# A change to a kernel

A Trainium2 kernel in Tile for eight cores. Each change is traced through the code before it is run; then its result is given, and at the end why.

## The inputs

From the reference program:

~~~python
kernel_name = 'mk_flamingo_gated_d1_seqx_r4_ba1ed9'
~~~

The reference program's inputs, by name, type and shape, before any split over the cores:

~~~text
x: bfloat16 [4, 512, 512]
fside_BxS2xS2_0: bfloat16 [4, 512, 512]
ctx_1024: bfloat16 [4, 512, 256]
g_xattn: bfloat16 [1]
g_ffn: bfloat16 [1]
L0_ffn_gate_w: bfloat16 [16, 512]
L0_ffn_gate_b: bfloat16 [16]
L0_ffn_w1_shared: bfloat16 [512, 352]
L0_ffn_w2_shared: bfloat16 [352, 512]
L0_ffn_w3_shared: bfloat16 [512, 352]
L0_ffn_w1_routed: bfloat16 [16, 512, 352]
L0_ffn_w2_routed: bfloat16 [16, 352, 512]
L0_ffn_w3_routed: bfloat16 [16, 512, 352]
~~~

## The kernel

This version passes the check below.

~~~python
from concourse import mybir
import concourse.bass as bass
from concourse.masks import make_identity
F32 = mybir.dt.float32
BF16 = mybir.dt.bfloat16
FP16 = mybir.dt.float16
I16 = mybir.dt.int16
I32 = mybir.dt.int32
ALU = mybir.AluOpType
ACTF = mybir.ActivationFunctionType
AX = mybir.AxisListType
EPSQ = 1e-6
QMAX = 127.0
RND = 1536.0
NRES = 9
def input_shard_spec():
    ab = ("core_a", "core_b")
    return {
        "x": (ab, None, None),
        "fside_BxS2xS2_0": (ab, None, None),
        "ctx_1024": (ab, None, None),
    }
def rsqrt_newton(nc, pool, x, shape, tag, iters=3):
    i = pool.tile(shape, I32, name=f"{tag}_i")
    y = pool.tile(shape, F32, name=f"{tag}_y")
    u = pool.tile(shape, F32, name=f"{tag}_u")
    nc.vector.tensor_scalar(i[:], x.bitcast(I32), 1, None, ALU.arith_shift_right)
    nc.vector.tensor_scalar(y[:].bitcast(I32), i[:], -1.0, 1597463007.0, ALU.mult, ALU.add)
    for _ in range(iters):
        nc.vector.scalar_tensor_tensor(u[:], y[:], -0.5, y[:], ALU.mult, ALU.mult)
        nc.vector.tensor_tensor(u[:], u[:], x, ALU.mult)
        nc.vector.scalar_tensor_tensor(y[:], u[:], 1.5, y[:], ALU.add, ALU.mult)
    return y
def kernel(tc, ins, outs):
    nc = tc.nc
    V, S, G, T, SP = nc.vector, nc.scalar, nc.gpsimd, nc.tensor, nc.sync
    out = outs[0]
    x, guw, dw = ins["x"], ins["fside_BxS2xS2_0"], ins["ctx_1024"]
    NE, H = 16, 352
    CH = [(0, 128), (128, 128), (256, 96)]
    half = nc.vector.partition_id() % 2
    with (
        tc.sbuf_pool(name="const", bufs=1) as cp,
        tc.sbuf_pool(name="wts", bufs=1) as wp,
        tc.sbuf_pool(name="keep", bufs=1) as kp,
    ):
        xb = kp.tile([128, 4, 512], BF16, name="xb")
        wg = kp.tile([128, 4, 512], BF16, name="wg")
        wd = kp.tile([128, 4, 256], BF16, name="wd")
        for h, q in enumerate((SP, S)):
            q.dma_start(xb[:, 2 * h:2 * h + 2, :], x[0, h * 256:(h + 1) * 256, :].rearrange("(p j) d -> p j d", j=2))
        SP.dma_start(wg[:], guw[0].rearrange("(j p) d -> p j d", p=128))
        S.dma_start(wd[:], dw[0].rearrange("(j p) d -> p j d", p=128))
        gcol = cp.tile([128, 2], BF16, name="gcol")
        SP.dma_start(gcol[:, 0:1], ins["g_xattn"][None, :].to_broadcast([128, 1]))
        SP.dma_start(gcol[:, 1:2], ins["g_ffn"][None, :].to_broadcast([128, 1]))
        gwr = cp.tile([16, 512], BF16, name="gwr")
        SP.dma_start(gwr[:], ins["L0_ffn_gate_w"][:, :])
        gb = cp.tile([128, 16], BF16, name="gb")
        SP.dma_start(gb[:], ins["L0_ffn_gate_b"][None, :].to_broadcast([128, 16]))
        W1, W3, W2 = [], [], []
        def load_expert(pool, e):
            if e == 0:
                s1, s3, s2 = (ins[f"L0_ffn_w{i}_shared"][:, :] for i in (1, 3, 2))
            else:
                s1, s3, s2 = (ins[f"L0_ffn_w{i}_routed"][e - 1] for i in (1, 3, 2))
            w1 = pool.tile([128, 4, H], BF16, name=f"w1_{e}")
            w3 = pool.tile([128, 4, H], BF16, name=f"w3_{e}")
            w2 = pool.tile([128, 3, 512], BF16, name=f"w2_{e}")
            SP.dma_start(w1[:], s1.rearrange("(k p) h -> p k h", p=128))
            SP.dma_start(w3[:], s3.rearrange("(k p) h -> p k h", p=128))
            SP.dma_start(w2[:, 0:2, :], s2[0:256, :].rearrange("(k p) d -> p k d", p=128))
            SP.dma_start(w2[0:96, 2, :], s2[256:352, :])
            W1.append(w1)
            W3.append(w3)
            W2.append(w2)
        for e in range(NRES):
            load_expert(wp, e)
        idf = cp.tile([128, 128], F32, name="idf")
        make_identity(nc, idf[:])
        idb = cp.tile([128, 128], BF16, name="idb")
        idh = cp.tile([128, 128], FP16, name="idh")
        G.tensor_copy(idh[:], idf[:])
        G.tensor_copy(idb[:], idf[:])
        sel = cp.tile([16, 16, 128], BF16, name="sel")
        G.tensor_copy(sel[:], idb[0:16, 0:16].unsqueeze(2).to_broadcast([16, 16, 128]))
        hlf = cp.tile([128, 4], F32, name="hlf")
        G.memset(hlf[:, 0:2], 0.5)
        G.memset(hlf[:, 2:4], -0.5)
        ones = cp.tile([128, 128], FP16, name="ones")
        G.memset(ones[:], 1.0)
        epsc = cp.tile([128, 1], F32, name="epsc")
        V.memset(epsc[:], 1e-5)
        tg = cp.tile([128, 2], F32, name="tg")
        x1 = kp.tile([128, 2, 512], F32, name="x1")
        x2 = kp.tile([128, 2, 512], BF16, name="x2")
        x2T = kp.tile([128, 4, 256], BF16, name="x2T")
        probsT = kp.tile([16, 256], BF16, name="probsT")
        with (
            tc.sbuf_pool(name="s1", bufs=1) as sp,
            tc.psum_pool(name="p1", bufs=1) as pp,
        ):
            def small(n, name, dt=F32):
                return sp.tile([128, n], dt, name=name)
            st = sp.tile([128, 4, 6], F32, name="st")
            mv = sp.tile([128, 4, 2], F32, name="mv")
            sd, rs = small(4, "sd"), small(4, "rs")
            xn = sp.tile([128, 4, 512], FP16, name="xn")
            xa = sp.tile([128, 4, 512], FP16, name="xa")
            wa = sp.tile([128, 4, 512], BF16, name="wa")
            wda = sp.tile([128, 4, 256], BF16, name="wda")
            xm2 = sp.tile([128, 2, 512], FP16, name="xm2")
            xm1 = sp.tile([128, 512], FP16, name="xm1")
            dum = small(1, "dum")
            S.activation(dum[:], epsc[:], ACTF.Sqrt)
            for h in range(2):
                hs = slice(2 * h, 2 * h + 2)
                for j in (2 * h, 2 * h + 1):
                    V.bn_stats(st[:, j, :], xb[:, j, :])
                for j in (2 * h, 2 * h + 1):
                    V.bn_aggr(mv[:, j, :], st[:, j, :])
                S.activation(sd[:, hs], mv[:, hs, 1], ACTF.Sqrt, bias=epsc[:])
                V.reciprocal(rs[:, hs], sd[:, hs])
                for j in (2 * h, 2 * h + 1):
                    V.tensor_scalar(xn[:, j, :], xb[:, j, :], mv[:, j, 0:1], rs[:, j:j + 1], ALU.subtract, ALU.mult)
                V.tensor_scalar(xa[:, hs, :].bitcast(I16), xn[:, hs, :].bitcast(I16), 0x7FFF, None, ALU.bitwise_and)
                V.tensor_tensor(xm2[:, h, :], xa[:, 2 * h, :], xa[:, 2 * h + 1, :], ALU.max)
            V.tensor_tensor(xm1[:], xm2[:, 0, :], xm2[:, 1, :], ALU.max)
            for j in range(4):
                S.activation(wa[:, j, :], wg[:, j, :], ACTF.Abs)
            S.activation(wda[:], wd[:], ACTF.Abs)
            wm2 = sp.tile([128, 2, 512], BF16, name="wm2")
            wm1 = sp.tile([128, 512], BF16, name="wm1")
            V.tensor_tensor(wm2[:], wa[:, 0:2, :], wa[:, 2:4, :], ALU.max)
            V.tensor_tensor(wm1[:], wm2[:, 0, :], wm2[:, 1, :], ALU.max)
            def col_amax_T(m, c, ident, tag):
                ps = pp.tile([128, c, 128], m.dtype, name="ca", tag="ca", bufs=2)
                for k in range(c):
                    T.transpose(ps[:, k, :], m[:, k * 128:(k + 1) * 128], ident)
                am = small(c, f"{tag}_am")
                V.tensor_reduce(am[:], ps[:], axis=AX.X, op=ALU.max)
                return am
            def inv_floor(am, c, tag):
                V.tensor_scalar(am[:], am[:], EPSQ, None, ALU.max)
                iv = small(c, f"{tag}_iv")
                V.reciprocal(iv[:], am[:])
                return iv
            awg = col_amax_T(wm1, 4, idb[:], "wg")
            awgi = inv_floor(awg, 4, "wg")
            axx = col_amax_T(xm1, 4, idh[:], "xx")
            def bcast(col, c, tag):
                ps = pp.tile([128, c * 128], F32, name=f"bc_{tag}", tag="bc", bufs=2)
                for k in range(c):
                    T.transpose(ps[:, k * 128:(k + 1) * 128], col[:, k:k + 1].to_broadcast([128, 128]), idf[:])
                return ps
            r1, s0, s1_, y1_ = (small(4, f"q1_{i}") for i in range(4))
            V.scalar_tensor_tensor(r1[:], axx[:], EPSQ, awgi[:], ALU.max, ALU.mult)
            S.activation(s0[:], r1[:], ACTF.Sqrt)
            V.tensor_scalar(s1_[:], s0[:], EPSQ, None, ALU.max)
            sbp = bcast(s1_, 4, "s1")
            V.reciprocal(y1_[:], s1_[:])
            ybp = bcast(y1_, 4, "y1")
            sb = sp.tile([128, 512], F32, name="sb")
            yb = sp.tile([128, 512], F32, name="yb")
            S.copy(sb[:], sbp[:])
            S.copy(yb[:], ybp[:])
            zc = small(1, "zc")
            V.tensor_scalar(zc[:], s0[:, 0:1], 0.0, None, ALU.min)
            S.activation(tg[:], gcol[:], ACTF.Tanh, bias=zc[:])
            def quant(js, n, src, srca, bsb, bps, mx, iv, dst, by_pool, tag):
                c = n // 128
                m = len(js)
                lo, hi = js[0], js[-1] + 1
                for j in js:
                    scr = sp.tile([128, n], BF16, name="scr", tag="scr", bufs=2)
                    V.tensor_tensor_reduce(scr[:], srca[:, j, :], bps, 1.0, 0.0, ALU.mult, ALU.max, accum_out=mx[:, j:j + 1])
                V.tensor_scalar(mx[:, lo:hi], mx[:, lo:hi], EPSQ, 1.0 / QMAX, ALU.max, ALU.mult)
                V.reciprocal(iv[:, lo:hi], mx[:, lo:hi])
                qi = sp.tile([128, m, n], I16, name="qi", tag="qi", bufs=2)
                q = sp.tile([128, m, n], BF16, name="q", tag="q", bufs=2)
                for i, j in enumerate(js):
                    if j in by_pool:
                        t = sp.tile([128, n], F32, name="t", tag="t", bufs=4)
                        G.tensor_tensor(t[:], src[:, j, :], bsb, ALU.mult)
                        S.mul(qi[:, i, :], t[:], iv[:, j:j + 1])
                    else:
                        V.scalar_tensor_tensor(qi[:, i, :], src[:, j, :], iv[:, j:j + 1], bps, ALU.mult, ALU.mult)
                V.tensor_scalar(q[:], qi[:], QMAX, -QMAX, ALU.min, ALU.max)
                ps = pp.tile([128, c, m * 128], BF16, name="qT", tag="qT", bufs=2)
                for i in range(m):
                    for k in range(c):
                        T.transpose(ps[:, k, i * 128:(i + 1) * 128], q[:, i, k * 128:(k + 1) * 128], idb[:])
                S.copy(dst, ps[:])
            wqT = sp.tile([128, 4, 512], BF16, name="wqT")
            xqT = sp.tile([128, 4, 512], BF16, name="xqT")
            wsc, wiv, xsc, xiv = (small(4, f"sc_{i}") for i in range(4))
            for js in ((0, 1), (2, 3)):
                quant(js, 512, wg, wa, sb[:], sbp[:], wsc, wiv, wqT[:, :, js[0] * 128:(js[1] + 1) * 128], (1, 2, 3), "w")
            for js in ((0, 1), (2, 3)):
                quant(js, 512, xn, xa, yb[:], ybp[:], xsc, xiv, xqT[:, :, js[0] * 128:(js[1] + 1) * 128], (1, 3), "x")
            wscp = bcast(wsc, 4, "wsc")
            wscb = sp.tile([128, 512], F32, name="wscb")
            S.copy(wscb[:], wscp[:])
            dm2 = sp.tile([128, 2, 256], BF16, name="dm2")
            dm1 = sp.tile([128, 256], BF16, name="dm1")
            V.tensor_tensor(dm2[:], wda[:, 0:2, :], wda[:, 2:4, :], ALU.max)
            V.tensor_tensor(dm1[:], dm2[:, 0, :], dm2[:, 1, :], ALU.max)
            awd = col_amax_T(dm1, 2, idb[:], "wd")
            awdi = inv_floor(awd, 2, "wd")
            gwT = sp.tile([128, 4, 16], FP16, name="gwT")
            pg = pp.tile([128, 4, 16], BF16, name="pg", tag="ca", bufs=2)
            for k in range(4):
                T.transpose(pg[:, k, :], gwr[:, k * 128:(k + 1) * 128], idb[0:16, 0:16])
            V.tensor_copy(gwT[:], pg[:])
            psg = pp.tile([128, 16], F32, name="psg", tag="ca", bufs=2)
            for k in range(4):
                T.matmul(psg[:], ones[:], gwT[:, k, :], start=(k == 0), stop=(k == 3))
            gsum = small(16, "gsum")
            V.tensor_copy(gsum[:], psg[:])
            gb5 = sp.tile([128, 2, 16], F32, name="gb5")
            V.tensor_scalar(gb5[:], gb[:].unsqueeze(1).to_broadcast([128, 2, 16]), 0.5, None, ALU.add)
            a = sp.tile([128, 4, 256], F32, name="a")
            am = sp.tile([128, 256], F32, name="am")
            aa = sp.tile([128, 4, 256], F32, name="aa")
            for j in range(4):
                ph = pp.tile([128, 512], F32, name="ph", tag="ph", bufs=2)
                for k in range(4):
                    T.matmul(ph[:], xqT[:, k, j * 128:(j + 1) * 128], wqT[:, k, :], start=(k == 0), stop=(k == 3))
                hh = sp.tile([128, 512], F32, name="hh", bufs=2)
                V.tensor_tensor(hh[:], ph[:], wscb[:], ALU.mult)
                sg = sp.tile([128, 256], F32, name="sg", bufs=2)
                S.activation(sg[:], hh[:, 0:256], ACTF.Silu, scale=xsc[:, j:j + 1])
                V.scalar_tensor_tensor(a[:, j, :], hh[:, 256:512], xsc[:, j:j + 1], sg[:], ALU.mult, ALU.mult)
                S.activation(aa[:, j, :], a[:, j, :], ACTF.Abs)
                if j == 1:
                    V.tensor_tensor(am[:], aa[:, 0, :], aa[:, 1, :], ALU.max)
                elif j > 1:
                    V.tensor_tensor(am[:], aa[:, j, :], am[:], ALU.max)
            axa = col_amax_T(am, 2, idf[:], "xa")
            r2, s2_, y2_ = (small(2, f"q2_{i}") for i in range(3))
            V.scalar_tensor_tensor(r2[:], axa[:], EPSQ, awdi[:], ALU.max, ALU.mult)
            G.tensor_tensor(s2_[:], r2[:], hlf[:, 0:2], ALU.pow)
            V.tensor_scalar(s2_[:], s2_[:], EPSQ, None, ALU.max)
            s2p = bcast(s2_, 2, "s2")
            V.reciprocal(y2_[:], s2_[:])
            y2p = bcast(y2_, 2, "y2")
            sb2 = sp.tile([128, 256], F32, name="sb2")
            S.copy(sb2[:], s2p[:])
            dqT = sp.tile([128, 2, 512], BF16, name="dqT")
            aqT = sp.tile([128, 2, 256], BF16, name="aqT")
            dsc, div = small(4, "dsc"), small(4, "div")
            asc, aiv = small(2, "asc"), small(2, "aiv")
            ao = sp.tile([128, 2, 256], F32, name="ao")
            aoa = sp.tile([128, 2, 256], F32, name="aoa")
            V.tensor_copy(ao[:], a[:, bass.ds(half * 2, 2), :])
            V.tensor_copy(aoa[:], aa[:, bass.ds(half * 2, 2), :])
            quant((0, 1), 256, wd, wda, sb2[:], s2p[:], dsc, div, dqT[:, :, 0:256], (1,), "d")
            quant((2, 3), 256, wd, wda, sb2[:], s2p[:], dsc, div, dqT[:, :, 256:512], (2, 3), "d")
            quant((0, 1), 256, ao, aoa, None, y2p[:], asc, aiv, aqT[:], (), "a")
            dscp = bcast(dsc, 4, "dsc")
            dscb = sp.tile([128, 512], F32, name="dscb")
            S.copy(dscb[:], dscp[:])
            V.tensor_scalar(asc[:], asc[:], tg[:, 0:1], None, ALU.mult)
            st2 = sp.tile([128, 2, 6], F32, name="st2")
            mv2 = sp.tile([128, 2, 2], F32, name="mv2")
            rs2, ve2, hrs, nm2 = small(2, "rs2"), small(2, "ve2"), small(2, "hrs"), small(2, "nm2")
            lg = sp.tile([128, 2, 16], F32, name="lg")
            sc = sp.tile([128, 2, 16], F32, name="sc")
            pls = []
            for j in range(2):
                py = pp.tile([128, 512], F32, name="py", tag="ph", bufs=2)
                for k in range(2):
                    T.matmul(py[:], aqT[:, k, j * 128:(j + 1) * 128], dqT[:, k, :], start=(k == 0), stop=(k == 1))
                yy = sp.tile([128, 512], F32, name="yy", bufs=2)
                V.scalar_tensor_tensor(yy[:], py[:], asc[:, j:j + 1], dscb[:], ALU.mult, ALU.mult)
                V.tensor_tensor(x1[:, j, :], yy[:], xb[:, bass.ds(half * 2 + j, 1), :].rearrange("p a d -> p (a d)"), ALU.add)
                tp = pp.tile([128, 4, 128], F32, name="x1T", tag="qT", bufs=2)
                for k in range(4):
                    T.transpose(tp[:, k, :], x1[:, j, k * 128:(k + 1) * 128], idf[:])
                hi = sp.tile([128, 4, 128], FP16, name="hi", bufs=2)
                lo = sp.tile([128, 4, 128], FP16, name="lo", bufs=2)
                S.copy(hi[:], tp[:])
                V.bn_stats(st2[:, j, :], x1[:, j, :])
                V.tensor_tensor(lo[:], tp[:], hi[:], ALU.subtract)
                V.bn_aggr(mv2[:, j, :], st2[:, j, :])
                pl = pp.tile([128, 16], F32, name="pl", tag="ca", bufs=2)
                for k in range(4):
                    T.matmul(pl[:], hi[:, k, :], gwT[:, k, :], start=(k == 0), stop=False)
                for k in range(4):
                    T.matmul(pl[:], lo[:, k, :], gwT[:, k, :], start=False, stop=(k == 3))
                pls.append(pl)
            V.tensor_scalar(ve2[:], mv2[:, :, 1], 1e-5, None, ALU.add)
            G.tensor_tensor(rs2[:], ve2[:], hlf[:, 2:4], ALU.pow)
            V.tensor_scalar(nm2[:], mv2[:, :, 0], -1.0, None, ALU.mult)
            V.tensor_scalar(hrs[:], rs2[:], 0.5, None, ALU.mult)
            for j in range(2):
                V.scalar_tensor_tensor(lg[:, j, :], gsum[:], nm2[:, j:j + 1], pls[j][:], ALU.mult, ALU.add)
                S.activation(sc[:, j, :], lg[:, j, :], ACTF.Tanh, scale=hrs[:, j:j + 1])
            sc2 = sp.tile([128, 2, 16], F32, name="sc2")
            t8 = sp.tile([128, 2, 8], F32, name="t8")
            ssum = small(2, "ssum")
            probs = sp.tile([128, 2, 16], BF16, name="probs")
            V.scalar_tensor_tensor(sc[:], sc[:], 0.5, gb5[:], ALU.mult, ALU.add)
            for j in range(2):
                V.max(t8[:, j, :], sc[:, j, :])
            V.memset(t8[:, :, 4:8], -3e38)
            for j in range(2):
                V.match_replace(sc2[:, j, :], t8[:, j, :], sc[:, j, :], -3e38)
            V.tensor_reduce(ssum[:], t8[:, :, 0:4], axis=AX.X, op=ALU.add)
            V.tensor_tensor(sc2[:], sc2[:], sc[:], ALU.not_equal)
            V.reciprocal(ssum[:], ssum[:])
            V.tensor_tensor(sc2[:], sc2[:], sc[:], ALU.mult)
            for j in range(2):
                V.tensor_scalar(x2[:, j, :], x1[:, j, :], mv2[:, j, 0:1], rs2[:, j:j + 1], ALU.subtract, ALU.mult)
            ppT = pp.tile([16, 256], BF16, name="ppT", tag="bc", bufs=2)
            for j in range(2):
                V.tensor_scalar(probs[:, j, :], sc2[:, j, :], ssum[:, j:j + 1], None, ALU.mult)
                T.transpose(ppT[:, j * 128:(j + 1) * 128], probs[:, j, :], idb[:])
            V.tensor_copy(probsT[:], ppT[:])
            for j in range(2):
                ps = pp.tile([128, 4, 128], BF16, name="x2p", tag="qT", bufs=2)
                for k in range(4):
                    T.transpose(ps[:, k, :], x2[:, j, k * 128:(k + 1) * 128], idb[:])
                S.copy(x2T[:, :, j * 128:(j + 1) * 128], ps[:])
        fin = kp.tile([128, 2, 512], BF16, name="fin")
        with (
            tc.sbuf_pool(name="wts2", bufs=1, reuse_waits="tile") as wp2,
            tc.sbuf_pool(name="m1", bufs=2) as mp,
            tc.psum_pool(name="pacc", bufs=1) as pa,
            tc.psum_pool(name="ph", bufs=1) as ph_,
        ):
            for e in range(NRES, NE + 1):
                load_expert(wp2, e)
            acc = [pa.tile([128, 512], F32, name=f"acc{j}") for j in range(2)]
            for e in range(NE + 1):
                h1 = ph_.tile([128, 4, 256], F32, name="h1")
                h3 = ph_.tile([128, 4, 256], F32, name="h3")
                for wt, hp in ((W1[e], h1), (W3[e], h3)):
                    for c, (o, m) in enumerate(CH):
                        for k in range(4):
                            T.matmul(hp[0:m, c, :], wt[:, k, o:o + m], x2T[:, k, :], start=(k == 0), stop=(k == 3))
                g = mp.tile([128, 3, 256], BF16, name="g")
                if e == 0:
                    for c, (o, m) in enumerate(CH):
                        sl = mp.tile([128, 256], F32, name="sl")
                        S.activation(sl[0:m], h1[0:m, c, :], ACTF.Silu)
                        V.tensor_tensor(g[0:m, c, :], h3[0:m, c, :], sl[0:m], ALU.mult)
                else:
                    pb = ph_.tile([128, 256], F32, name="pb")
                    T.matmul(pb[:], sel[:, e - 1, :], probsT[:], start=True, stop=True)
                    hc = mp.tile([128, 3, 256], F32, name="hc")
                    for c, (o, m) in enumerate(CH):
                        S.copy(hc[0:m, c, :], h1[0:m, c, :])
                        V.tensor_tensor(hc[0:m, c, :], h3[0:m, c, :], hc[0:m, c, :], ALU.mult)
                        S.activation(hc[0:m, c, :], hc[0:m, c, :], ACTF.Silu)
                        V.tensor_tensor(g[0:m, c, :], pb[0:m, :], hc[0:m, c, :], ALU.mult)
                for j in range(2):
                    for c, (o, m) in enumerate(CH):
                        T.matmul(acc[j][:], g[0:m, c, j * 128:(j + 1) * 128], W2[e][0:m, c, :],
                                 start=(e == 0 and c == 0), stop=(e == NE and c == 2))
            for j in range(2):
                V.scalar_tensor_tensor(fin[:, j, :], acc[j][:], tg[:, 1:2], x1[:, j, :], ALU.mult, ALU.add)
        every_pool = tc.sbuf_pool(name="evp", bufs=1)
        every = every_pool.__enter__().tile([128, 8, 2, 512], BF16, name="every")
        with tc.collective(replica_groups=[list(range(8))], shared_outs=[every[:]], sems=1) as cc:
            (recv,) = cc.sems
            cc.remote_dma_broadcast_einops(every[:], fin[:], remote_sem=recv, repeat="R p j d -> S p R j d")
            cc.wait_inc(recv, 16, acquire=[every[:]])
        SP.dma_start(out[:, :, :].flatten_outer_dims().rearrange("(r p j) d -> p r (j d)", r=8, j=2),
                     every[:].rearrange("p r j d -> p r (j d)"))
        every_pool.__exit__(None, None, None)
~~~

## The check

Each version is built for the chip and then run in the instruction-level simulator with its race detector on. The run must end, and the outputs must be finite and agree with the reference within bounds. A version can fail by a data race, a semaphore race, a deadlock, NaN or inf, wrong values, a read of memory that it has not written, or a refusal by the build. The simulator fills memory that was never written with NaN and refuses most reads of bytes that still belong to an earlier tile. Tile gives a tile its slot at its first write; tiles of one tag take their slots in the order in which the code first writes them, while other ready work may be reordered; a deadlock over slots is found when the kernel is built.

## Change 1, to the kernel above

~~~diff
--- before.py
+++ after.py
@@ -1,6 +1,6 @@
 from concourse import mybir
 import concourse.bass as bass
-from concourse.masks import make_identity
+from concourse.masks import make_identity, make_upper_triangular
 F32 = mybir.dt.float32
 BF16 = mybir.dt.bfloat16
 FP16 = mybir.dt.float16
@@ -12,7 +12,7 @@
 EPSQ = 1e-6
 QMAX = 127.0
 RND = 1536.0
-NRES = 9
+NRES = 10
 def input_shard_spec():
     ab = ("core_a", "core_b")
     return {
@@ -37,16 +37,18 @@
     out = outs[0]
     x, guw, dw = ins["x"], ins["fside_BxS2xS2_0"], ins["ctx_1024"]
     NE, H = 16, 352
-    CH = [(0, 128), (128, 128), (256, 96)]
+    CO = (0, 128, 224)
     half = nc.vector.partition_id() % 2
     with (
         tc.sbuf_pool(name="const", bufs=1) as cp,
         tc.sbuf_pool(name="wts", bufs=1) as wp,
         tc.sbuf_pool(name="keep", bufs=1) as kp,
     ):
-        xb = kp.tile([128, 4, 512], BF16, name="xb")
-        wg = kp.tile([128, 4, 512], BF16, name="wg")
-        wd = kp.tile([128, 4, 256], BF16, name="wd")
+        sp_pool = tc.sbuf_pool(name="s1", bufs=1)
+        sp = sp_pool.__enter__()
+        xb = sp.tile([128, 4, 512], BF16, name="xb")
+        wg = sp.tile([128, 4, 512], BF16, name="wg")
+        wd = sp.tile([128, 4, 256], BF16, name="wd")
         for h, q in enumerate((SP, S)):
             q.dma_start(xb[:, 2 * h:2 * h + 2, :], x[0, h * 256:(h + 1) * 256, :].rearrange("(p j) d -> p j d", j=2))
         SP.dma_start(wg[:], guw[0].rearrange("(j p) d -> p j d", p=128))
@@ -70,7 +72,8 @@
             SP.dma_start(w1[:], s1.rearrange("(k p) h -> p k h", p=128))
             SP.dma_start(w3[:], s3.rearrange("(k p) h -> p k h", p=128))
             SP.dma_start(w2[:, 0:2, :], s2[0:256, :].rearrange("(k p) d -> p k d", p=128))
-            SP.dma_start(w2[0:96, 2, :], s2[256:352, :])
+            G.memset(w2[0:32, 2, :], 0.0)
+            SP.dma_start(w2[32:128, 2, :], s2[256:352, :])
             W1.append(w1)
             W3.append(w3)
             W2.append(w2)
@@ -82,8 +85,14 @@
         idh = cp.tile([128, 128], FP16, name="idh")
         G.tensor_copy(idh[:], idf[:])
         G.tensor_copy(idb[:], idf[:])
-        sel = cp.tile([16, 16, 128], BF16, name="sel")
-        G.tensor_copy(sel[:], idb[0:16, 0:16].unsqueeze(2).to_broadcast([16, 16, 128]))
+        iop = cp.tile([128, 1024], FP16, name="iop")
+        io1 = cp.tile([128, 256], BF16, name="io1")
+        tri = cp.tile([128, 128], BF16, name="tri")
+        oneb = cp.tile([128, 128], BF16, name="oneb")
+        G.memset(oneb[:], 1.0)
+        make_upper_triangular(nc, tri[:], val=1.0, diag=False)
+        G.iota(iop[:], [[1, 1024]], base=1, channel_multiplier=0, allow_small_or_imprecise_dtypes=True)
+        G.iota(io1[:], [[1, 256]], base=1, channel_multiplier=0, allow_small_or_imprecise_dtypes=True)
         hlf = cp.tile([128, 4], F32, name="hlf")
         G.memset(hlf[:, 0:2], 0.5)
         G.memset(hlf[:, 2:4], -0.5)
@@ -95,11 +104,11 @@
         x1 = kp.tile([128, 2, 512], F32, name="x1")
         x2 = kp.tile([128, 2, 512], BF16, name="x2")
         x2T = kp.tile([128, 4, 256], BF16, name="x2T")
-        probsT = kp.tile([16, 256], BF16, name="probsT")
-        with (
-            tc.sbuf_pool(name="s1", bufs=1) as sp,
-            tc.psum_pool(name="p1", bufs=1) as pp,
-        ):
+        r1k = kp.tile([128, 2, 16], F32, name="r1k")
+        cnt = kp.tile([128, 2, 16], I32, name="cnt")
+        k8 = kp.tile([128, 2, 8], F32, name="k8")
+        p8 = kp.tile([128, 2, 8], F32, name="p8")
+        with tc.psum_pool(name="p1", bufs=1) as pp:
             def small(n, name, dt=F32):
                 return sp.tile([128, n], dt, name=name)
             st = sp.tile([128, 4, 6], F32, name="st")
@@ -300,66 +309,166 @@
             t8 = sp.tile([128, 2, 8], F32, name="t8")
             ssum = small(2, "ssum")
             probs = sp.tile([128, 2, 16], BF16, name="probs")
+            ssum = small(2, "ssum")
             V.scalar_tensor_tensor(sc[:], sc[:], 0.5, gb5[:], ALU.mult, ALU.add)
             for j in range(2):
                 V.max(t8[:, j, :], sc[:, j, :])
             V.memset(t8[:, :, 4:8], -3e38)
             for j in range(2):
                 V.match_replace(sc2[:, j, :], t8[:, j, :], sc[:, j, :], -3e38)
-            V.tensor_reduce(ssum[:], t8[:, :, 0:4], axis=AX.X, op=ALU.add)
-            V.tensor_tensor(sc2[:], sc2[:], sc[:], ALU.not_equal)
-            V.reciprocal(ssum[:], ssum[:])
-            V.tensor_tensor(sc2[:], sc2[:], sc[:], ALU.mult)
+            mk = sp.tile([128, 2, 16], BF16, name="mk")
+            V.tensor_tensor(mk[:], sc2[:], sc[:], ALU.not_equal)
+            rk = pp.tile([128, 2, 16], F32, name="rk", tag="ca", bufs=2)
+            cn = pp.tile([128, 16], F32, name="cn", tag="bc", bufs=2)
+            T.matmul(cn[:], oneb[:], mk[:, 0, :], start=True, stop=False)
+            T.matmul(cn[:], oneb[:], mk[:, 1, :], start=False, stop=True)
+            T.matmul(rk[:, 0, :], tri[:], mk[:, 0, :], start=True, stop=True)
+            T.matmul(rk[:, 1, :], oneb[:], mk[:, 0, :], start=True, stop=False)
+            T.matmul(rk[:, 1, :], tri[:], mk[:, 1, :], start=False, stop=True)
+            V.tensor_scalar(cnt[:, 0, :], cn[:], 1.0, None, ALU.max)
+            V.scalar_tensor_tensor(r1k[:], rk[:], 1.0, mk[:], ALU.add, ALU.mult)
+            cum = small(16, "cum")
+            one16 = small(16, "one16")
+            G.memset(one16[:], 1.0)
+            V.tensor_tensor_scan(cum[:], one16[:], cn[:], 0.0, ALU.mult, ALU.add)
+            V.scalar_tensor_tensor(cnt[:, 1, :], cum[:], 256.0, cn[:], ALU.add, ALU.subtract)
             for j in range(2):
                 V.tensor_scalar(x2[:, j, :], x1[:, j, :], mv2[:, j, 0:1], rs2[:, j:j + 1], ALU.subtract, ALU.mult)
-            ppT = pp.tile([16, 256], BF16, name="ppT", tag="bc", bufs=2)
-            for j in range(2):
-                V.tensor_scalar(probs[:, j, :], sc2[:, j, :], ssum[:, j:j + 1], None, ALU.mult)
-                T.transpose(ppT[:, j * 128:(j + 1) * 128], probs[:, j, :], idb[:])
-            V.tensor_copy(probsT[:], ppT[:])
             for j in range(2):
                 ps = pp.tile([128, 4, 128], BF16, name="x2p", tag="qT", bufs=2)
                 for k in range(4):
                     T.transpose(ps[:, k, :], x2[:, j, k * 128:(k + 1) * 128], idb[:])
                 S.copy(x2T[:, :, j * 128:(j + 1) * 128], ps[:])
+            off = small(16, "off")
+            V.tensor_tensor(off[:], cum[:], cn[:], ALU.subtract)
+            pk = sp.tile([128, 2, 16], F32, name="pk")
+            pr = sp.tile([128, 2, 16], F32, name="pr")
+            V.tensor_reduce(ssum[:], t8[:, :, 0:4], axis=AX.X, op=ALU.add)
+            V.reciprocal(ssum[:], ssum[:])
+            V.tensor_tensor(pr[:], sc[:], mk[:], ALU.mult)
+            V.tensor_scalar(ssum[:], ssum[:], 0.25, None, ALU.mult)
+            for j in range(2):
+                V.tensor_tensor(pk[:, j, :], mk[:, j, :], off[:], ALU.mult)
+                V.tensor_tensor(pk[:, j, :], pk[:, j, :], r1k[:, j, :], ALU.add)
+                V.scalar_tensor_tensor(pk[:, j, :], pr[:, j, :], ssum[:, j:j + 1], pk[:, j, :], ALU.mult, ALU.add)
+                V.max(k8[:, j, :], pk[:, j, :])
+            ki = sp.tile([128, 2, 8], I32, name="ki")
+            V.tensor_copy(ki[:], k8[:])
+            V.tensor_copy(p8[:], ki[:])
+            V.tensor_tensor(pk[:, :, 0:8], k8[:], p8[:], ALU.subtract)
+            V.tensor_copy(k8[:], p8[:])
+            V.tensor_scalar(p8[:], pk[:, :, 0:8], 4.0, None, ALU.mult)
+        sp_pool.__exit__(None, None, None)
         fin = kp.tile([128, 2, 512], BF16, name="fin")
+        YW = 1536
         with (
             tc.sbuf_pool(name="wts2", bufs=1, reuse_waits="tile") as wp2,
             tc.sbuf_pool(name="m1", bufs=2) as mp,
-            tc.psum_pool(name="pacc", bufs=1) as pa,
-            tc.psum_pool(name="ph", bufs=1) as ph_,
+            tc.psum_pool(name="ph", bufs=1) as pp,
         ):
             for e in range(NRES, NE + 1):
                 load_expert(wp2, e)
-            acc = [pa.tile([128, 512], F32, name=f"acc{j}") for j in range(2)]
-            for e in range(NE + 1):
-                h1 = ph_.tile([128, 4, 256], F32, name="h1")
-                h3 = ph_.tile([128, 4, 256], F32, name="h3")
-                for wt, hp in ((W1[e], h1), (W3[e], h3)):
-                    for c, (o, m) in enumerate(CH):
+            yT = mp.tile([128, 4, YW], BF16, name="yT", bufs=1)
+            yn = mp.tile([128, 8, 512], BF16, name="yn", bufs=1)
+            C = mp.tile([128, 8, 256], BF16, name="C", bufs=1)
+            def hbuf():
+                return pp.tile([128, 6, 256], F32, name="h", tag="h", bufs=2)
+            def gbuf(shape=(128, 4, 256), dt=F32):
+                return pp.tile(list(shape), dt, name="g", tag="g", bufs=1)
+            h = hbuf()
+            for i, wt in ((0, W1[0]), (3, W3[0])):
+                for c, o in enumerate(CO):
+                    for k in range(4):
+                        T.matmul(h[:, i + c, :], wt[:, k, o:o + 128], x2T[:, k, :], start=(k == 0), stop=(k == 3))
+            sl = mp.tile([128, 3, 256], F32, name="hc")
+            gs = mp.tile([128, 3, 256], BF16, name="g3")
+            S.activation(sl[:], h[:, 0:3, :], ACTF.Silu)
+            V.tensor_tensor(gs[:], h[:, 3:6, :], sl[:], ALU.mult)
+            acc = gbuf((128, 2, 512))
+            for j in range(2):
+                for c in range(3):
+                    T.matmul(acc[:, j, :], gs[:, c, j * 128:(j + 1) * 128], W2[0][:, c, :], start=(c == 0), stop=(c == 2))
+            for j in range(2):
+                V.scalar_tensor_tensor(x1[:, j, :], acc[:, j, :], tg[:, 1:2], x1[:, j, :], ALU.mult, ALU.add)
+            PE_, ACT_, DVE_ = mybir.EngineType.PE, mybir.EngineType.Activation, mybir.EngineType.DVE
+            _, npe = nc.values_load_multi_w_load_instructions(cnt[0:1, 0, :], engines=[PE_], min_val=1, max_val=256)
+            _, nact = nc.values_load_multi_w_load_instructions(cnt[0:1, 0, :], engines=[ACT_], min_val=1, max_val=256)
+            _, oact = nc.values_load_multi_w_load_instructions(cnt[0:1, 1, :], engines=[ACT_], min_val=256, max_val=1280)
+            rp, ra3, ra4, ryi, ryo = {}, {}, {}, {}, {}
+            X, HH = {}, {}
+            def shapes(e):
+                rp[e] = nc.tensor.shape_register(e)
+                nc.tensor.move_shape([rp[e]], [[(1, npe[e])]])
+                ra3[e], ra4[e], ryi[e], ryo[e] = (nc.scalar.shape_register(4 * (e % 4) + i) for i in range(4))
+                n = nact[e]
+                nc.scalar.move_shape([ra3[e], ra4[e], ryi[e], ryo[e]],
+                                     [[(1, n), (256, 3)], [(1, n), (256, 4)], [(1, n), (0, 2), (256, 4)],
+                                      [(1, n), (oact[e], 2), (YW, 4)]])
+            def gather(e):
+                P = mp.tile([128, 2, 256], BF16, name="P", bufs=3)
+                for j in range(2):
+                    V.tensor_scalar(P[:, j, :], io1[:], r1k[:, j, e:e + 1], None, ALU.is_equal)
+                g = gbuf()
+                for k in range(4):
+                    for j in range(2):
+                        T.matmul(g[:, k, :].shape_from_register(rp[e]), x2[:, j, k * 128:(k + 1) * 128],
+                                 P[:, j, :].shape_from_register(rp[e]), start=(j == 0), stop=(j == 1))
+                X[e] = mp.tile([128, 4, 256], BF16, name="xg", bufs=2)
+                S.activation(X[e][:].shape_from_register(ra4[e]), g[:].shape_from_register(ra4[e]), ACTF.Copy)
+            def up(e):
+                h = hbuf()
+                for i, wt in ((0, W1[e + 1]), (3, W3[e + 1])):
+                    for c, o in enumerate(CO):
                         for k in range(4):
-                            T.matmul(hp[0:m, c, :], wt[:, k, o:o + m], x2T[:, k, :], start=(k == 0), stop=(k == 3))
-                g = mp.tile([128, 3, 256], BF16, name="g")
-                if e == 0:
-                    for c, (o, m) in enumerate(CH):
-                        sl = mp.tile([128, 256], F32, name="sl")
-                        S.activation(sl[0:m], h1[0:m, c, :], ACTF.Silu)
-                        V.tensor_tensor(g[0:m, c, :], h3[0:m, c, :], sl[0:m], ALU.mult)
-                else:
-                    pb = ph_.tile([128, 256], F32, name="pb")
-                    T.matmul(pb[:], sel[:, e - 1, :], probsT[:], start=True, stop=True)
-                    hc = mp.tile([128, 3, 256], F32, name="hc")
-                    for c, (o, m) in enumerate(CH):
-                        S.copy(hc[0:m, c, :], h1[0:m, c, :])
-                        V.tensor_tensor(hc[0:m, c, :], h3[0:m, c, :], hc[0:m, c, :], ALU.mult)
-                        S.activation(hc[0:m, c, :], hc[0:m, c, :], ACTF.Silu)
-                        V.tensor_tensor(g[0:m, c, :], pb[0:m, :], hc[0:m, c, :], ALU.mult)
+                            T.matmul(h[:, i + c, :].shape_from_register(rp[e]), wt[:, k, o:o + 128],
+                                     X[e][:, k, :].shape_from_register(rp[e]), start=(k == 0), stop=(k == 3))
+                hc = mp.tile([128, 3, 256], F32, name="hc")
+                S.activation(hc[:].shape_from_register(ra3[e]), h[:, 0:3, :].shape_from_register(ra3[e]), ACTF.Copy)
+                V.tensor_tensor(hc[:], h[:, 3:6, :], hc[:], ALU.mult)
+                HH[e] = mp.tile([128, 3, 256], BF16, name="g3")
+                S.activation(HH[e][:].shape_from_register(ra3[e]), hc[:].shape_from_register(ra3[e]), ACTF.Silu)
+            def down(e):
+                y = gbuf()
+                for k in range(4):
+                    for c in range(3):
+                        T.matmul(y[:, k, :].shape_from_register(rp[e]), W2[e + 1][:, c, k * 128:(k + 1) * 128],
+                                 HH[e][:, c, :].shape_from_register(rp[e]), start=(c == 0), stop=(c == 2))
+                S.activation(yT[:].rearrange("p k (b s) -> p k b s", s=256).shape_from_register(ryo[e]),
+                             y[:].unsqueeze(2).to_broadcast([128, 4, YW // 256, 256]).shape_from_register(ryi[e]), ACTF.Copy)
+            def weights():
                 for j in range(2):
-                    for c, (o, m) in enumerate(CH):
-                        T.matmul(acc[j][:], g[0:m, c, j * 128:(j + 1) * 128], W2[e][0:m, c, :],
-                                 start=(e == 0 and c == 0), stop=(e == NE and c == 2))
-            for j in range(2):
-                V.scalar_tensor_tensor(fin[:, j, :], acc[j][:], tg[:, 1:2], x1[:, j, :], ALU.mult, ALU.add)
+                    Wt = mp.tile([128, 1024], BF16, name="Wt", bufs=2)
+                    for k in range(4):
+                        d = Wt if k == 0 else mp.tile([128, 1024], BF16, name="Wk", bufs=1)
+                        V.tensor_scalar(d[:], iop[:], k8[:, j, k:k + 1], p8[:, j, k:k + 1], ALU.is_equal, ALU.mult)
+                        if k:
+                            V.tensor_tensor(Wt[:], Wt[:], d[:], ALU.add)
+                    cps = gbuf((128, 8, 128), BF16)
+                    for t in range(8):
+                        T.transpose(cps[:, t, :], Wt[:, t * 128:(t + 1) * 128], idb[:])
+                    S.copy(C[:, :, j * 128:(j + 1) * 128], cps[:])
+            shapes(0)
+            gather(0)
+            for e in range(NE):
+                up(e)
+                if e + 1 < NE:
+                    shapes(e + 1)
+                    gather(e + 1)
+                if e:
+                    down(e - 1)
+                if e == 8:
+                    weights()
+            down(NE - 1)
+            acc = gbuf((128, 2, 512))
+            for t in range(8):
+                ps = pp.tile([128, 512], BF16, name="yps", tag="h", bufs=2)
+                for k in range(4):
+                    T.transpose(ps[:, k * 128:(k + 1) * 128], yT[:, k, 256 + t * 128:384 + t * 128], idb[:])
+                (S.copy if t % 2 else V.tensor_copy)(yn[:, t, :], ps[:])
+                for j in range(2):
+                    T.matmul(acc[:, j, :], C[:, t, j * 128:(j + 1) * 128], yn[:, t, :], start=(t == 0), stop=(t == 7))
+            for j in range(2):
+                V.scalar_tensor_tensor(fin[:, j, :], acc[:, j, :], tg[:, 1:2], x1[:, j, :], ALU.mult, ALU.add)
         every_pool = tc.sbuf_pool(name="evp", bufs=1)
         every = every_pool.__enter__().tile([128, 8, 2, 512], BF16, name="every")
         with tc.collective(replica_groups=[list(range(8))], shared_outs=[every[:]], sems=1) as cc:
~~~

### Trace

1. Hunks in order.
 - Import of `make_upper_triangular`; `NRES` 9 to 10; `CH` becomes `CO = (0, 128, 224)`.
 - `xb`, `wg`, `wd` move from keep to pool `s1`, now opened by hand.
 - `w2[:, 2, :]`: rows 0-31 zeroed, rows 32-127 loaded.
 - `sel` goes; `iop`, `io1`, `tri`, `oneb` come. `probsT` goes; `r1k`, `cnt`, `k8`, `p8` come.
 - The router tail computes ranks, counts, offsets and packed keys, using PSUM tags `ca` and `bc`.
 - The expert phase becomes gather, up, down and combine, with PSUM tags `h` (bufs=2) and `g` (bufs=1), shape registers, and tiles `yT`, `yn`, `C`, `P`, `xg`, `hc`, `g3`, `Wt`, `Wk`.

2. Weight chunks. The third chunk takes hidden columns 224..351; its first 32 repeat 224..255. `G.memset(w2[0:32, 2, :], 0.0)` zeroes their down weights, and rows 32..127 hold `s2[256:352]`, which is 96 rows. The repeat adds nothing, and 128 rows are fully defined.

3. Does SBUF fit? An expert is 2816+2816+3072 = 8704 B per partition.
 - Resident 10: 87040. wts2 with 7: 60928.
 - const: 32+1024+32+512+256+256+2048+512+256+256+32+256+32+32 = 5536.
 - keep: 4096+2048+2048+128+128+64+64+2048 = 10624.
 - m1: yT 12288, yn 8192, C 4096, hc 6144, g3 3072, xg 4096, P 3072, Wt 4096, Wk 2048 = 47104.
 - Sum: 211232 against about 208 KiB, so about 1600 B remain. The Trainium skill's SBUF page gives about 208 KiB usable.
 - Phase one: s1 adds up to about 101400, giving about 204600. It fits.

4. PSUM. `h` is 6*256*4 = 6144 B, three banks, twice: six. `g` is 4096 B, two banks, once. Total eight. Two groups share a bank in `h` (256 fp32 each), but each k loop ends before the next `start`, so a cleared bit belongs to a finished group. The two halves of the final `acc` lie in different banks, so interleaving over t is harmless.

5. Ranks. `tri` is strictly upper, so `tri.T @ mk` counts earlier tokens; the j=1 rank adds the ones product of j=0. `r1k = (rk+1)*mk` runs 1..count. The scan gives cum = 1*state + cn, inclusive, and cnt[1] = 256 + cum - cn. With top-4 of 256 tokens the counts sum to 1024. `io1` reaches 256, exact in BF16; `iop` reaches 1024, exact in FP16.

6. Packed keys. pk = off + rank + 1 + 0.25*prob. At 1024 an fp32 step is near 1e-4, times 4 a small error in a probability. `V.max` finds four positive keys, conversion to int takes off the fraction, and `p8` is four times the rest. `Wt[token, slot]` is built from `iop == k8`, so slot off+rank matches column 256+off+rank of `yT`. The mapping agrees.

7. Is `ssum` a stall, being made twice in a bufs=1 pool? The first tile is never written and so takes no slot. `probs` likewise.

8. `yT`. `[(1, n), (oact[e], 2), (YW, 4)]` writes columns 0..n-1 as scratch and oact..oact+n-1. For an empty expert n=1; its column is rewritten by the next nonempty one, or is column 1280, which the readback (256..1279) leaves out. All 1024 read columns get written.

9. Slots by order. `g`: shared acc, gather 0, gather 1, gather 2, down 0, and so on; each is evacuated by an ACT or DVE read before the next first write. `g3`: gs, HH0, HH1; HH2 needs HH0, and `down(0)` precedes `up(2)`. `xg`: X[e] is read in `up(e)` before X[e+2] is made. ACT shape registers repeat after four experts: `shapes(4)` is called in trip 3, after `down(0)` in trip 1. No cycle here.

10. Partial tiles. In `up(e)` the matmuls write `h[:, i + c, :].shape_from_register(rp[e])`, so only n of 256 columns in each chunk. Then `S.activation(hc[:].shape_from_register(ra3[e]), ...)` writes n columns of each of three chunks. Next comes `V.tensor_tensor(hc[:], h[:, 3:6, :], hc[:], ALU.mult)`, with no shape register. Who wrote columns n..255?

11. First trip by numbers. The shared expert takes `h` slot 0 and `hc` slot 0, both written in full. `up(0)` takes slot 1 of each. Counts average 1024/16 = 64; with n = 64 the ACT copy fills 64 of 256 columns of `hc` slot 1, leaving 192 per chunk. No memset or earlier `m1` tile has written slot 1. Those bytes were never written, or were left by an `s1` tile whose pool closed. The `h` slot's remainder likewise holds `p1` leavings or virgin PSUM: `ca` tiles of 1 KiB, for example, leave the upper half of a 2 KiB bank untouched.

12. Does a later line make this harmless? The Silu that follows reads only n columns, so the junk never reaches the values. That protects the result but not the access: the DVE instruction still reads 256 columns of both operands. A middle trip repeats it: `up(1)` in slot 0 reads columns n.. left by the shared expert's tile. `DVE_` is named but no count is loaded for it, so the DVE has no runtime length. Only n = 256 for every expert would cover the reads, and the counts cannot all be 256.

13. Remaining places. `P`, `Wt`, `cps`, `C` and `yn` are written whole before they are read. `X[e]`, `HH[e]` and `y` are written and read with the same n. `fin` is written whole. How the builder records a register-shaped write is not printed, which leaves some room for the full-tile read being accepted.

14. Weighing. The arithmetic, space and order hold. The one fault is the unshaped multiply in `up`, met at expert 0 on every schedule. The forecast is a read of bytes that this tile has not written, ahead of NaN from the same columns.

Verdict before the run: it reads memory that it has not written, or goes out of bounds (chance of passing: 36 in 100).

### Result

The version read memory that it had not written, or went out of bounds.

~~~text
concourse.bass_interp.WorkerFailure: Worker process crashed during simulation: 1 (exit code 1), 2 (exit code 1), 3 (exit code 1), 4 (exit code 1), 5 (exit code 1), 6 (exit code 1), 7 (exit code 1), 8 (exit code 1)
Worker 1 raised RuntimeError: Attempt to read data for psum tensor h_1309 (id: 37) accessed memory that's potentially conflicting with
- x1T_618 (line 286, id: 25)
- x1T_644 (line 286, id: 28)
- x2p_701 (line 338, id: 32)
~~~

## Trying a fix

Steps 10 to 12 found this fault. Worker 1's message names `h_1309`, likely the tile of `up(0)`: its chunks 3 to 5, read whole by `V.tensor_tensor`, still hold `x1T_618`, `x1T_644` and `x2p_701`, tiles of tag `qT`. Both operands need defined columns past n.

~~~diff
--- before.py
+++ after.py
@@ -418,4 +418,5 @@
             def up(e):
                 h = hbuf()
+                V.memset(h[:, 3:6, :], 0.0)
                 for i, wt in ((0, W1[e + 1]), (3, W3[e + 1])):
                     for c, o in enumerate(CO):
@@ -424,4 +425,5 @@
                                      X[e][:, k, :].shape_from_register(rp[e]), start=(k == 0), stop=(k == 3))
                 hc = mp.tile([128, 3, 256], F32, name="hc")
+                V.memset(hc[:], 0.0)
                 S.activation(hc[:].shape_from_register(ra3[e]), h[:, 0:3, :].shape_from_register(ra3[e]), ACTF.Copy)
                 V.tensor_tensor(hc[:], h[:, 3:6, :], hc[:], ALU.mult)
~~~

Each `h` and `hc` tile of `up` now has every byte of the multiply's operands written before the n-column writes. `start` still overwrites the zeros, and columns past n stay zero. No space is added: PSUM stays at eight banks. The memset becomes the first write of its tile, in code order, so no slot cycle appears. The later gather, `yT` and combine code has not been proven by a run and could hide a second fault. Chance of passing: 72 in 100.

The patched version passed the check.

The run confirms that zeros written before the n-column writes satisfy the check; the patched version was not run on a chip. This cures the fault that the check reports, since the multiply now reads only bytes written for its own tiles; by the code the memsets change no value that reaches the output. The multiply still has no run-time length and covers all 256 columns. A count loaded for `DVE_` and a shape register on the multiply was the other place to mend. The `hc` memset was not tested alone.

## Why change 1 failed

The rule that decides the case is the stated check: a read is judged by the bytes it covers, not by whether its result is used, and the simulator refuses most reads of bytes that still belong to an earlier tile, the vector multiply's among them. A later write of n columns does not make the rest of the tile its own.

Before the change, the matmuls wrote `hp[0:m, c, :]` and the copy and multiply took `[0:m, c, :]`, all 256 columns on the same rows.

By the code, only the checker objects: the junk products stay in columns that the `ra3`-shaped Silu never reads. No run on a chip is shown.

The trace in hindsight. The forecast was right. Step 10 decided it by asking who wrote columns n to 255, and step 12 showed that the junk is read but never used. Step 11 offered `ca` tiles as an example of what lay below; the tiles named are of tag `qT`. The doubt in step 13, about how a register-shaped write is recorded, is settled: the full read of `h` was refused, and the patched version, which writes those columns first, passed. That run also bears out the space, order and arithmetic of the rest.

To carry over. When a change makes writers of a tile run to a runtime length, check that each reader of that tile, on every engine, stays within the length written or finds the rest written; here the vector multiply kept the static shape.
